# A change to a kernel

A Trainium2 kernel in raw Bass. Each change is traced through the code before it is run; then its result is given, and at the end why.

## The inputs

From the reference program:

~~~python
kernel_name = 'mk_flamingo_gated_d1_seqx_r8_c08eb0'
~~~

The reference program's inputs, by name, type and shape:

~~~text
x: float32 [64, 64, 128]
ctx_512: float32 [64, 64, 64]
g_xattn: float32 [1]
g_ffn: float32 [1]
L0_xattn_Wq: float32 [128, 128]
L0_xattn_bq: float32 [128]
L0_xattn_Wk: float32 [64, 128]
L0_xattn_bk: float32 [128]
L0_xattn_Wv: float32 [64, 128]
L0_xattn_bv: float32 [128]
L0_ffn_Wr: float32 [128, 8]
L0_ffn_br: float32 [8]
L0_ffn_W1: float32 [8, 128, 512]
L0_ffn_W2: float32 [8, 512, 128]
~~~

## The kernel

This version passes the check below. Parts that the changes do not touch are left out, as marked.

~~~python
from contextlib import ExitStack
import concourse.bass as bass
from concourse import mybir
P = 128
F32 = mybir.dt.float32
BF16 = mybir.dt.bfloat16
I32 = mybir.dt.int32
ALU = mybir.AluOpType
ACT = mybir.ActivationFunctionType
AX = mybir.AxisListType
LN_EPS = 1e-5
GT = 4
# ... lines 13 to 19 stand in the diff
    return g + 1 + CREDIT
def attention_moe(nc, x, ctx_in, g_xattn, g_ffn, Wq, bq, Wk, bk, Wv, bv, Wr, br, W1, W2, out):
    B, S, D = x.shape
    KD = ctx_in.shape[2]
    KA = KD + 1
    E, _, F = W1.shape
    N = B * S
    TILES = N // P
    NG = TILES // GT
    FC = F // P
    FFN_TILES = (N + E * (P - 1)) // P
    REGION = N + P
# ... lines 32 to 34 left out
    assert D == P and S == 64 and KD == 64 and GT * P == 512 and NG % 2 == 0 and NG > LEAD and F == 512
    assert (E - 1) * REGION // P < 256
    assert ROW == D + 4 and SPARE < E
    scratch = nc.dram_tensor("scratch", (E * REGION + SPARE * P, ROW), F32, kind="Internal").ap()
# ... lines 39 to 41 left out
    with ExitStack() as stack:
        def sb(name, shape, dt=F32):
            return stack.enter_context(nc.sbuf_tensor(name, shape, dt))
        def sem(name):
            return stack.enter_context(nc.semaphore(name))
        x_all = sb("x_all", [P, TILES * D])
        w1_sb = sb("w1_sb", [P, E * F])
        w2_sb = sb("w2_sb", [P, E * FC * D])
        wq_sb = sb("wq_sb", [P, D])
        wk_sb = sb("wk_sb", [KA, D])
        wv_sb = sb("wv_sb", [KA, D])
        wvg_sb = sb("wvg_sb", [KA, D + 1])
        bq_col = sb("bq_col", [P, 1])
        wr_sb = sb("wr_sb", [P, E])
        br_sb = sb("br_sb", [P, E])
        gates = sb("gates", [P, 2])
        tanh_gates = sb("tanh_gates", [P, 2])
        ident = sb("ident", [P, P])
# ... lines 60 to 66 stand in the diff
        wqT_sb = sb("wqT_sb", [P, D])
        wkT_sb = sb("wkT_sb", [P, KA])
# ... lines 69 to 74 stand in the diff
        stats1 = sb("stats1", [P, TILES, 6])
        stats2 = sb("stats2", [P, GT, 6])
        mv2 = [sb(f"mv2_{i}", [P, GT, 2]) for i in range(2)]
        xn = [sb(f"xn_{i}", [P, GT, D]) for i in range(2)]
        xnT = [sb(f"xnT_{i}", [P, GT * P]) for i in range(2)]
        ctxT = [sb(f"ctxT_{i}", [KA, GT * P]) for i in range(2)]
        qT = [sb(f"qT_{i}", [KA, GT * P]) for i in range(2)]
        rowmax = sb("rowmax", [P, GT])
        shifted = [sb(f"shifted_{i}", [P, GT, S]) for i in range(2)]
        probs = [sb(f"probs_{i}", [P, GT, P]) for i in range(2)]
# ... lines 85 to 96 stand in the diff
        onehot = [sb(f"onehot_{i}", [P, GT, E], BF16) for i in range(2)]
        group_sum = sb("group_sum", [P, E])
        so_far = [sb(f"so_far_{i}", [P, E], BF16) for i in range(2)]
        place_of = sb("place_of", [P, GT, E])
        pad_rows = sb("pad_rows", [P, ROW])
        multiples = sb("multiples", [1, E, TILES])
        tile_no = sb("tile_no", [1, TABLE * TW, E])
        tile_row = sb("tile_row", [1, TABLE * TW])
        ones_e = sb("ones_e", [1, E])
        counts = sb("counts", [1, E])
        pad_at = sb("pad_at", [1, E], I32)
        full = sb("full", [1, E, TILES])
# ... lines 109 to 117 left out
        tok = [sb(f"tok_{i}", [P, ROW]) for i in range(RING)]
        tokn = [sb(f"tokn_{i}", [P, D]) for i in range(2)]
        toknT = [sb(f"toknT_{i}", [P, P]) for i in range(2)]
        w1_now = [sb(f"w1_now_{i}", [P, F]) for i in range(2)]
        hT = [sb(f"hT_{i}", [P, F]) for i in range(2)]
        bank_xT = stack.enter_context(nc.psum_tensor("bank_xT", [P, 512], F32))
        bank_ctx = stack.enter_context(nc.psum_tensor("bank_ctx", [P, 512], F32))
        bank_q = stack.enter_context(nc.psum_tensor("bank_q", [P, 512], F32))
        bank_s = stack.enter_context(nc.psum_tensor("bank_s", [P, 512], F32))
        bank_p = stack.enter_context(nc.psum_tensor("bank_p", [P, 512], F32))
        bank_m = stack.enter_context(nc.psum_tensor("bank_m", [P, 512], F32))
        banks_o = stack.enter_context(nc.psum_tensor("banks_o", [P, 2, 512], F32))
        s_ps = bank_s[:, 0:GT * S].rearrange("p (t k) -> p t k", t=GT)
        lg_ps = bank_ctx[:, 0:GT * E].rearrange("p (t e) -> p t e", t=GT)
        pf_ps = bank_ctx[:, GT * E:2 * GT * E].rearrange("p (t e) -> p t e", t=GT)
# ... lines 133 to 139 stand in the diff
        x_in = [sem("x_in0"), sem("x_in1"), sem("x_in_rest")]
        ctx_in_sem = [sem("ctx_in0"), sem("ctx_in1")]
        attn_w_in, route_w_in, expert_w_in = sem("attn_w_in"), sem("route_w_in"), sem("expert_w_in")
# ... lines 143 to 167 stand in the diff
            sem("table_ready"), sem("pads_written"))
        pads_ready = sem("pads_ready")
        tok_in = [sem(f"tok_in{i}") for i in range(RING)]
        tok_out = [sem(f"tok_out{i}") for i in range(RING)]
        ffn_dve = tokn_ready, toknT_copied, y_added = stages("tokn_ready", "toknT_copied", "y_added")
        ffn_pe = toknT_done, h_done, y_done = stages("toknT_done", "h_done", "y_done")
        gelu_done, w1_copied = sem("gelu_done"), sem("w1_copied")
        def steps(eng, body):
            for k in range(LEAD):
                body(k, k // 2, k % 2)
# ... lines 178 to 185 stand in the diff
        def tiles(eng, body, iteration=None, last=None):
            with eng.Fori(0, LOOPS) as i:
                if iteration:
                    iteration(i)
                for u in range(RING):
                    body(i * RING + u, i, u)
            if last:
                last()
            for j in range(LOOPS * RING, FFN_TILES):
                body(j, LOOPS, j % RING)
        def give_credit(eng, sems):
            for s in sems:
                eng.sem_inc(s, CREDIT)
        def wait_apart(eng, s, count):
            eng.wait_ge(s, count)
            eng.sem_inc(wait_over, 1)
        block = stack.enter_context(nc.Block())
        @block.sync
        def _(sp):
            def load_x(g0, g1, which):
                sp.dma_start(x_all[:, g0 * GT * D:g1 * GT * D].rearrange("p (t d) -> p t d", d=D),
                             x_tok[:, g0 * GT:g1 * GT, :]).then_inc(x_in[which], 16)
            def load_ctx(g, p):
                sp.dma_start(ctx_sb[p][:, :, 0:KD], ctx_tok[:, bass.ds(g * GT, GT), :]).then_inc(ctx_in_sem[p], 16)
            def load_expert(e):
                sp.dma_start(w1_sb[:, bass.ds(e * F, F)], W1.rearrange("e p f -> p e f")[:, bass.ds(e, 1), :]
                             .rearrange("p a f -> p (a f)")).then_inc(expert_w_in, 16)
                sp.dma_start(w2_sb[:, bass.ds(e * F, F)].rearrange("p (c d) -> p c d", d=D),
                             W2.rearrange("e (c p) d -> p (e c) d", p=P)[:, bass.ds(e * FC, FC), :]
# ... lines 215 to 219 left out
            sp.dma_start(wk_sb[KD:KA, :], bk.rearrange("(a d) -> a d", a=1)).then_inc(attn_w_in, 16)
            sp.dma_start(wv_sb[0:KD, :], Wv).then_inc(attn_w_in, 16)
            sp.dma_start(wv_sb[KD:KA, :], bv.rearrange("(a d) -> a d", a=1)).then_inc(attn_w_in, 16)
# ... lines 223 to 226 left out
            load_x(2, NG, 2)
            load_ctx(1, 1)
            sp.dma_start(wr_sb[:], Wr).then_inc(route_w_in, 16)
            sp.dma_start(br_sb[:], br.partition_broadcast(P)).then_inc(route_w_in, 16)
            for e in range(E - NG + 2):
                load_expert(e)
            with sp.Fori(1, NG // 2) as i:
                for u in (0, 1):
                    g = i * 2 + u
                    sp.wait_ge(mix_done, nth(g - 2))
                    load_ctx(g, u)
                    load_expert(g + (E - NG))
            sp.wait_ge(pads_ready, 1)
            sp.dma_start(scratch[E * REGION:E * REGION + SPARE * P, :].rearrange("(t p) c -> p t c", p=P),
                         pad_rows[:].unsqueeze(1).broadcast_to([P, SPARE, ROW])).then_inc(spare_written, 16)
# ... lines 242 to 244 left out
            for e in range(E):
                at = sp.snap(regs[e], min_val=e * REGION, max_val=e * REGION + N)
                sp.dma_start(scratch[bass.ds(at, P), :], pad_rows[:]).then_inc(pads_written, 16)
# ... lines 248 to 252 left out
            def tile_rows(i, n):
                sp.reg_load(at_regs[0:n], tile_at[0:1, bass.ds(i * TW, n)])
                return [sp.snap(r, min_val=0, max_val=E * REGION + (SPARE - 1) * P) for r in at_regs[0:n]]
            def load_tile(at, u):
                sp.dma_start(tok[u][:], scratch[bass.ds(at, P), :]).then_inc(tok_in[u], 16)
            for u, at in enumerate(tile_rows(0, RING)):
                load_tile(at, u)
            with sp.Fori(1, LOOPS) as i:
                for u, at in enumerate(tile_rows(i, RING)):
                    sp.wait_ge(tok_out[u], i * 16)
                    load_tile(at, u)
            for u, at in enumerate(tile_rows(LOOPS, FFN_TILES - LOOPS * RING)):
                sp.wait_ge(tok_out[u], LOOPS * 16)
                load_tile(at, u)
            for u in range(RING):
                sp.wait_ge(tok_out[u], 16 * (LOOPS + (u < FFN_TILES - LOOPS * RING)))
        @block.gpsimd
        def _(pool):
            give_credit(pool, by_pool)
# ... lines 272 to 311 stand in the diff
                           allow_small_or_imprecise_dtypes=True)
            nc.gpsimd.iota(tile_row[:], [[RING * P, TABLE], [P, TW]], base=0, channel_multiplier=0,
                           allow_small_or_imprecise_dtypes=True)
            nc.gpsimd.iota(region_of[:], [[REGION, E]], base=0, channel_multiplier=0,
                           allow_small_or_imprecise_dtypes=True)
            nc.gpsimd.memset(ones_e[:], 1.0).then_inc(table_consts, 1)
            def norm2(g):
# ... lines 319 to 342 stand in the diff
                if g >= 1:
                    pool.wait_ge(rstd2_ready, nth(g - 1))
                    scatter_rows(g - 1)
            def scatter_tile(j, i, u):
                wait_apart(pool, y_added, nth(j))
                nc.gpsimd.indirect_dma_start(
                    out=out_tok, out_offset=bass.IndirectOffsetOnAxis(ap=tok[u][:, TOKEN:ROW].bitcast(I32), axis=0),
                    in_=tok[u][:, 0:D], in_offset=None, bounds_check=N - 1, oob_is_err=False).then_inc(tok_out[u], 16)
            tiles(pool, scatter_tile)
        @block.scalar
        def _(act):
            give_credit(act, by_act)
            act.sem_inc(gelu_done, CREDIT)
            act.wait_ge(attn_w_in, 16 * 8)
            nc.scalar.activation(tanh_gates[:], gates[:], ACT.Tanh).then_inc(gates_ready, 1)
            def body(k, i, u):
                def evacuate(dst, src, filled, freed, copied, g):
# ... lines 360 to 393 stand in the diff
                    act.wait_ge(qT_done, nth(k))
                    act.wait_ge(scores_done, nth(k - 2))
                    nc.scalar.activation(qT[u][:], bank_q[0:KA, :], ACT.Identity,
                                         bias=bqk_sb[:, 0:1]).then_inc(qT_copied, 1)
            act.wait_ge(folded_copied, 2)
            steps(act, body)
            def gelu(j, i, u):
                act.wait_ge(h_done, nth(j))
                act.wait_ge(y_done, nth(j - 2))
                nc.scalar.activation(hT[u % 2][:], h_ps[u % 2][:], ACT.Gelu).then_inc(gelu_done, 1)
            tiles(act, gelu)
        @block.vector
        def _(dve):
            give_credit(dve, by_dve)
            give_credit(dve, ffn_dve)
            def fold_weights():
                dve.wait_ge(attn_w_in, 16 * 8)
                dve.wait_ge(gates_ready, 1)
                nc.vector.tensor_scalar(wvg_sb[:, 0:D], wv_sb[:], tanh_gates[0:KA, 0:1], None, ALU.mult)
                nc.vector.memset(wvg_sb[0:KD, D:D + 1], 0.0)
                nc.vector.memset(wvg_sb[KD:KA, D:D + 1], 1.0).then_inc(wv_ready, 1)
                dve.wait_ge(wT_ready, 1)
                nc.vector.tensor_copy(wqT_sb[:], wT_ps)
                nc.vector.tensor_copy(wkT_sb[:], wkT_ps).then_inc(wT_copied, 1)
# ... lines 418 to 425 stand in the diff
                for t in range(2 * GT):
                    last = nc.vector.bn_stats(stats1[:, i * 2 * GT + t, :], x_of(i * 2, t))
                last.then_inc(bn1, 1)
                dve.wait_ge(bn1, i + 1)
# ... lines 430 to 445 stand in the diff
                dve.wait_ge(max_done, g + 1)
                dve.wait_ge(probs_ready, nth(g - 2))
# ... lines 448 to 472 stand in the diff
                    dve.wait_ge(routing, g * ROUTING + n)
                wide = [P, GT, E]
                dve.wait_ge(exp_ready, nth(g))
                link(nc.vector.tensor_scalar(one_plus[:], exp_neg[:], 1.0, None, ALU.add), 1)
                link(nc.vector.tensor_reduce(least[:], one_plus[:], AX.X, ALU.min), 2)
                link(nc.vector.tensor_tensor(is_max[:], one_plus[:], least[:].broadcast_to(wide), ALU.is_equal), 3)
                link(nc.vector.tensor_tensor(rank_max[:], is_max[:], first_wins[:], ALU.mult), 4)
                link(nc.vector.tensor_reduce(best[:], rank_max[:], AX.X, ALU.max), 5)
                dve.wait_ge(prefix_done, nth(g - 1))
# ... lines 482 to 493 stand in the diff
            def body(k, i, u):
# ... lines 495 to 509 stand in the diff
            dve.wait_ge(consts_ready, 3)
            steps(dve, body)
            table = [0]
            def link(ins):
                table[0] += 1
                ins.then_inc(table_step, 1)
                dve.wait_ge(table_step, table[0])
            deep = [1, TABLE * TW, E]
            dve.wait_ge(table_consts, 1)
            dve.wait_ge(counts_done, 1)
            link(nc.vector.tensor_copy(counts[:], cnt_ps[0:1, :]))
            nc.vector.tensor_tensor(pad_at[:], counts[:], region_of[:], ALU.add).then_inc(pad_at_ready, 1)
            link(nc.vector.tensor_tensor(full[:], counts[:].unsqueeze(2).broadcast_to([1, E, TILES]), multiples[:],
                                         ALU.is_gt))
            link(nc.vector.tensor_reduce(n_tiles[:], full[:], AX.X, ALU.add))
            link(nc.vector.tensor_tensor_scan(end_tile[:], ones_e[:], n_tiles[:], 0.0, ALU.mult, ALU.add))
            link(nc.vector.tensor_tensor(passed[:], end_tile[:].unsqueeze(1).broadcast_to(deep), tile_no[:], ALU.is_le))
            link(nc.vector.tensor_reduce(expert[:], passed[:], AX.X, ALU.add))
            link(nc.vector.tensor_tensor(passed_tiles[:], passed[:], n_tiles[:].unsqueeze(1).broadcast_to(deep), ALU.mult))
            link(nc.vector.tensor_reduce(first_tile[:], passed_tiles[:], AX.X, ALU.add))
            nc.vector.tensor_scalar(weights_at[:], expert[:], float(E - 1), float(F), ALU.min, ALU.mult)
            link(nc.vector.scalar_tensor_tensor(out=row_raw[:], in0=expert[:], scalar=float(REGION), in1=tile_row[:],
                                                op0=ALU.mult, op1=ALU.add))
            nc.vector.scalar_tensor_tensor(out=tile_at[:], in0=first_tile[:], scalar=float(-P), in1=row_raw[:],
                                           op0=ALU.mult, op1=ALU.add).then_inc(table_ready, 1)
# ... lines 535 to 542 stand in the diff
                nc.vector.tensor_copy(toknT[u % 2][:], tT_ps[u % 2]).then_inc(toknT_copied, 1)
            def copy_w1(u, at):
                nc.vector.tensor_copy(w1_now[u % 2][:], w1_sb[:, bass.ds(at, F)]).then_inc(w1_copied, 1)
            def residual2(j, u):
                dve.wait_ge(y_done, nth(j))
                nc.vector.scalar_tensor_tensor(out=tok[u][:, 0:D], in0=y_ps[u % 2], scalar=tok[u][:, SCALE:TOKEN],
                                               in1=tok[u][:, 0:D], op0=ALU.mult, op1=ALU.add).then_inc(y_added, 1)
            w_regs = [dve.alloc_register(f"wd{m}") for m in range(TW)]
            w_at = []
            def experts_of(i):
                dve.reg_load(w_regs, weights_at[0:1, bass.ds(i * TW, TW)])
                w_at[:] = [dve.snap(r, min_val=0, max_val=(E - 1) * F) for r in w_regs]
# ... lines 555 to 564 left out
            def tile(j, i, u):
                if not isinstance(j, int) or j + 2 < FFN_TILES:
                    copy_transposed(j + 2, u + 2)
                    copy_w1(u + 2, w_at[u + 2])
                if not isinstance(j, int) or j + 3 < FFN_TILES:
                    normalise_tile(j + 3, i + (u + 3) // RING, (u + 3) % RING)
                residual2(j, u)
            tiles(dve, tile, iteration=experts_of, last=lambda: experts_of(LOOPS))
        @block.tensor
        def _(pe):
            give_credit(pe, by_pe)
            give_credit(pe, ffn_pe)
            pe.wait_ge(consts_ready, 1)
            pe.wait_ge(attn_w_in, 16 * 8)
            nc.tensor.transpose(wT_ps, wq_sb[:], ident[:])
            nc.tensor.transpose(wkT_ps, wk_sb[:], ident[0:KA, 0:KA]).then_inc(wT_ready, 1)
# ... lines 581 to 591 stand in the diff
                pe.wait_ge(ctxT_copied, nth(g))
                pe.wait_ge(shifted_ready, nth(g - 1))
                for t in range(GT):
                    for b in range(2):
                        cols = slice(t * P + b * S, t * P + b * S + S)
                        last = nc.tensor.matmul(s_ps[b * S:b * S + S, t, :], qT[p][:, cols], ctxT[p][:, cols],
                                                start=True, stop=True)
                last.then_inc(scores_done, 1)
            def prefix(g, p):
                pe.wait_ge(onehot_ready, nth(g))
                nc.tensor.matmul(pf_ps, before[:], onehot[p][:], start=True, stop=False)
                for t in range(GT - 1):
                    nc.tensor.matmul(pf_ps[:, t + 1:GT, :], ones_b[:],
                                     onehot[p][:, t:t + 1, :].broadcast_to([P, GT - 1 - t, E]),
                                     start=False, stop=False)
                nc.tensor.matmul(pf_ps, ones_b[:], region_part[:], start=False, stop=False)
                nc.tensor.matmul(pf_ps, ones_b[:], so_far[p][:].unsqueeze(1).broadcast_to([P, GT, E]),
# ... lines 609 to 643 stand in the diff
                    last.then_inc(mix_done, 1)
                if live(k, 0):
# ... lines 646 to 664 stand in the diff
            w_regs = [pe.alloc_register(f"w{m}") for m in range(RING)]
            w_at = []
            def experts_of(i):
                pe.reg_load(w_regs, weights_at[0:1, bass.ds(i * TW, RING)])
                w_at[:] = [pe.snap(r, min_val=0, max_val=(E - 1) * F) for r in w_regs]
            def transpose_tile(j, u):
                pe.wait_ge(tokn_ready, nth(j))
                pe.wait_ge(toknT_copied, nth(j - 2))
                nc.tensor.transpose(tT_ps[u % 2], tokn[u % 2][:], ident[:]).then_inc(toknT_done, 1)
            def up(j, u):
                pe.wait_ge(toknT_copied, nth(j))
                pe.wait_ge(w1_copied, j + 1)
                pe.wait_ge(gelu_done, nth(j - 2))
                for c in range(FC):
                    last = nc.tensor.matmul(h_ps[u % 2][:, c * P:(c + 1) * P], w1_now[u % 2][:, c * P:(c + 1) * P],
                                            toknT[u % 2][:], start=True, stop=True)
                last.then_inc(h_done, 1)
            def down(j, u, at):
                pe.wait_ge(gelu_done, nth(j))
                pe.wait_ge(y_added, nth(j - 2))
                for c in range(FC):
                    last = nc.tensor.matmul(y_ps[u % 2], hT[u % 2][:, c * P:(c + 1) * P],
                                            w2_sb[:, bass.ds(at + c * D, D)], start=(c == 0), stop=(c == FC - 1))
                last.then_inc(y_done, 1)
# ... lines 689 to 694 left out
            def tile(j, i, u):
                if not isinstance(j, int) or j + 2 < FFN_TILES:
                    transpose_tile(j + 2, u)
                if not isinstance(j, int) or j + 1 < FFN_TILES:
                    up(j + 1, u + 1)
                down(j, u, w_at[u])
            tiles(pe, tile, iteration=experts_of, last=lambda: experts_of(LOOPS))
# ... lines 702 to 719 left out
~~~

## The check

Each version is built for the chip and then run in the instruction-level simulator with its race detector on. The run must end, and the outputs must be finite and agree with the reference within bounds. A version can fail by a data race, a semaphore race, a deadlock, NaN or inf, wrong values, a read of memory that it has not written, or a refusal by the build. The simulator fills memory that was never written with NaN and refuses most reads of bytes that still belong to an earlier tile. The race detector takes semaphore waits and drains, with what follows from them, as order. Queue order serves between TensorE's matmuls and transposes, except in the row-tile case below; on another engine it does not order a compute instruction's write after an earlier compute instruction's read, whatever the distance. It also counts as data races, when nothing orders them, two engines on one PSUM bank and 32-partition quadrant, reads included; two matmuls from different row tiles of one tiling mode into one bank and quadrant; and two Pool instructions in which different Q7 cores both read or both write the same 16 partitions, the cores being counted from each operand's start partition. A wait on an engine's compute instruction covers its earlier compute instructions. Most reads of SBUF or PSUM bytes last written under another tensor's name are refused, padding included.

## Change 1, to the kernel above

~~~diff
--- before.py
+++ after.py
@@ -13,7 +13,7 @@
 CREDIT = 2
 LEAD = 4
 RING = 6
-SHIFT, RSTD, SCALE, TOKEN, ROW = 128, 129, 130, 131, 132
+MEAN, RSTD, SCALE, TOKEN, ROW = 128, 129, 130, 131, 132
 def nth(g, last=None):
     if isinstance(g, int):
         g = max(g if last is None else min(g, last), -CREDIT)
@@ -60,7 +60,7 @@
         before = sb("before", [P, P], BF16)
         ones_b = sb("ones_b", [P, P], BF16)
         minus_half = sb("minus_half", [P, 2 * GT])
-        first_row = sb("first_row", [P, P])
+        averaging = sb("averaging", [P, P])
         region_part = sb("region_part", [P, GT, E], BF16)
         region_of = sb("region_of", [1, E])
         first_wins = sb("first_wins", [P, GT, E])
@@ -69,6 +69,7 @@
         mv1 = sb("mv1", [P, TILES, 2])
         rows = sb("rows", [P, TILES, ROW])
         row_at = sb("row_at", [P, TILES], I32)
+        wr_centred = sb("wr_centred", [P, E])
         wqk_sb = sb("wqk_sb", [P, KA])
         bqk_sb = sb("bqk_sb", [KA, 1])
         ctx_sb = [sb(f"ctx_{i}", [P, GT, KA]) for i in range(2)]
@@ -85,12 +86,14 @@
         probsT = [sb(f"probsT_{i}", [P, GT * P]) for i in range(2)]
         mixT = [sb(f"mixT_{i}", [KA, GT * P]) for i in range(2)]
         inv_sum = sb("inv_sum", [P, 2, GT // 2, 1])
-        x2n = [sb(f"x2n_{i}", [P, GT, D]) for i in range(2)]
-        x2nT = [sb(f"x2nT_{i}", [P, GT * P]) for i in range(2)]
+        x2 = [sb(f"x2_{i}", [P, GT, D]) for i in range(2)]
+        x2T = [sb(f"x2T_{i}", [P, GT * P]) for i in range(2)]
+        scaled = sb("scaled", [P, GT, E])
+        logits = sb("logits", [P, GT, E])
         exp_neg = sb("exp_neg", [P, GT, E])
         one_plus = sb("one_plus", [P, GT, E])
         least = sb("least", [P, GT, 1])
-        route_max = [sb(f"route_max_{i}", [P, GT, 1]) for i in range(2)]
+        route_max = sb("route_max", [P, GT, 1])
         is_max = sb("is_max", [P, GT, E])
         rank_max = sb("rank_max", [P, GT, E])
         best = sb("best", [P, GT, 1])
@@ -133,7 +136,7 @@
         cnt_ps = bank_ctx[:, 0:E]
         o_ps = banks_o[:, :, 0:2 * (D + 1)].rearrange("p b (t c) -> p b t c", c=D + 1)
         wT_ps, wkT_ps = bank_p[:, 0:D], bank_p[:, D:D + KA]
-        wqk_ps, bqk_ps = bank_m[:, 0:KA], bank_m[0:KA, KA:KA + 1]
+        wqk_ps, bqk_ps, wr_mean_ps = bank_m[:, 0:KA], bank_m[0:KA, KA:KA + 1], bank_m[:, D:D + E]
         tT_ps = [bank_xT[:, 0:P], bank_ctx[:, 0:P]]
         h_ps = [bank_q, bank_p]
         y_ps = [banks_o[:, 0, 0:D], banks_o[:, 1, 0:D]]
@@ -143,25 +146,27 @@
         zeroed, consts_ready, ids_ready, table_consts = (
             sem("zeroed"), sem("consts_ready"), sem("ids_ready"), sem("table_consts"))
         gates_ready, wv_ready = sem("gates_ready"), sem("wv_ready")
+        wr_mean_done, wr_ready = sem("wr_mean_done"), sem("wr_ready")
         wT_ready, wT_copied, folded, folded_copied = (
             sem("wT_ready"), sem("wT_copied"), sem("folded"), sem("folded_copied"))
         def stages(*names):
             return [sem(n) for n in names]
-        by_dve = xn_ready, shifted_ready, x2_ready, ln2_stats, onehot_ready, placed = stages(
-            "xn_ready", "shifted_ready", "x2_ready", "ln2_stats", "onehot_ready", "placed")
-        by_act = x2n_ready, xnT_copied, ctxT_copied, qT_copied, probs_ready, probsT_copied, mixT_copied, x2nT_copied, \
-            exp_ready = stages("x2n_ready", "xnT_copied", "ctxT_copied", "qT_copied", "probs_ready", "probsT_copied",
-                               "mixT_copied", "x2nT_copied", "exp_ready")
-        by_pe = xnT_done, ctxT_done, qT_done, scores_done, probsT_done, mix_done, attn_done, x2nT_done, \
+        by_dve = shifted_ready, x2_ready, ln2_stats, logits_ready, onehot_ready, placed = stages(
+            "shifted_ready", "x2_ready", "ln2_stats", "logits_ready", "onehot_ready", "placed")
+        by_act = xn_ready, xnT_copied, ctxT_copied, qT_copied, probs_ready, probsT_copied, mixT_copied, x2T_copied, \
+            exp_ready = stages("xn_ready", "xnT_copied", "ctxT_copied", "qT_copied", "probs_ready", "probsT_copied",
+                               "mixT_copied", "x2T_copied", "exp_ready")
+        by_pe = xnT_done, ctxT_done, qT_done, scores_done, probsT_done, mix_done, attn_done, x2T_done, \
             logits_done, prefix_done = stages("xnT_done", "ctxT_done", "qT_done", "scores_done", "probsT_done",
-                                              "mix_done", "attn_done", "x2nT_done", "logits_done", "prefix_done")
-        by_pool = rstd2_ready, scale_ready = stages("rstd2_ready", "scale_ready")
-        ln1_stats, rstd1_ready = sem("ln1_stats"), sem("rstd1_ready")
+                                              "mix_done", "attn_done", "x2T_done", "logits_done", "prefix_done")
+        by_pool = (rstd2_ready,) = stages("rstd2_ready")
+        ln1_stats, norm1_ready = sem("ln1_stats"), sem("norm1_ready")
         scattered = sem("scattered")
-        bn1, bn2, max_done, sums_done, routing = (
-            sem("bn1"), sem("bn2"), sem("max_done"), sem("sums_done"), sem("routing"))
+        bn1, bn2, aggregated, max_done, sums_done, scaled_done, routing, place_done = (
+            sem("bn1"), sem("bn2"), sem("aggregated"), sem("max_done"), sem("sums_done"), sem("scaled_done"),
+            sem("routing"), sem("place_done"))
         ROUTING = 8
-        eps1, eps2, pow2 = sem("eps1"), sem("eps2"), sem("pow2")
+        eps1, pow1 = sem("eps1"), sem("pow1")
         wait_over, spare_written = sem("wait_over"), sem("spare_written")
         counts_done, counts_copied, pad_at_ready, table_step, table_ready, pads_written = (
             sem("counts_done"), sem("counts_copied"), sem("pad_at_ready"), sem("table_step"),
@@ -178,8 +183,10 @@
             with eng.Fori(LEAD // 2, NG // 2) as i:
                 for u in (0, 1):
                     body(i * 2 + u, i, u)
-            for k in range(NG, NG + 3):
+            for k in range(NG, NG + 4):
                 body(k, k // 2, k % 2)
+        def x_of(g, t):
+            return x_all[:, bass.ds(g * (GT * D) + t * D, D)]
         def live(k, lag):
             return not isinstance(k, int) or 0 <= k - lag < NG
         LOOPS = FFN_TILES // RING
@@ -272,40 +279,41 @@
             nc.gpsimd.memset(ident[:], 0.0).then_inc(zeroed, 1)
             nc.gpsimd.memset(minus_half[:], -0.5)
             nc.gpsimd.memset(before[:], 0.0)
-            nc.gpsimd.memset(first_row[:], 0.0).then_inc(zeroed, 1)
+            nc.gpsimd.memset(averaging[:], 1.0 / D).then_inc(zeroed, 1)
             pool.wait_ge(zeroed, 1)
             nc.gpsimd.affine_select(out=ident[:], in_=ident[:], compare_op=ALU.not_equal, fill=1.0, base=0,
                                     pattern=[[-1, P]], channel_multiplier=1)
             nc.gpsimd.memset(ctx_sb[0][:, :, KD:KA], 1.0)
             nc.gpsimd.memset(ctx_sb[1][:, :, KD:KA], 1.0).then_inc(consts_ready, 1)
-            def rstd1(i):
-                var = mv1[:, i * 2 * GT:(i + 1) * 2 * GT, 1:2]
+            def norm1(i):
+                mean, var = (mv1[:, i * 2 * GT:(i + 1) * 2 * GT, c:c + 1] for c in (0, 1))
                 pool.wait_ge(ln1_stats, i + 1)
                 nc.gpsimd.tensor_scalar(var, var, LN_EPS, None, ALU.add).then_inc(eps1, 1)
                 pool.wait_ge(eps1, i + 1)
-                nc.gpsimd.tensor_tensor(var, var, minus_half[:].unsqueeze(2), ALU.pow).then_inc(rstd1_ready, 1)
-            rstd1(0)
+                nc.gpsimd.tensor_scalar(mean, mean, -1.0, None, ALU.mult)
+                nc.gpsimd.tensor_tensor(var, var, minus_half[:].unsqueeze(2), ALU.pow).then_inc(pow1, 1)
+                pool.wait_ge(pow1, i + 1)
+                nc.gpsimd.tensor_tensor(mean, mean, var, ALU.mult).then_inc(norm1_ready, 1)
+            norm1(0)
             nc.gpsimd.memset(probs[0][:], 0.0)
             nc.gpsimd.memset(probs[1][:], 0.0).then_inc(consts_ready, 1)
-            rstd1(1)
+            norm1(1)
             pool.wait_ge(zeroed, 2)
             nc.gpsimd.affine_select(out=before[:], in_=before[:], compare_op=ALU.is_ge, fill=1.0, base=0,
                                     pattern=[[-1, P]], channel_multiplier=1)
-            nc.gpsimd.affine_select(out=first_row[:], in_=first_row[:], compare_op=ALU.not_equal, fill=1.0, base=0,
-                                    pattern=[[0, P]], channel_multiplier=1)
             nc.gpsimd.memset(ones_b[:], 1.0)
             nc.gpsimd.memset(so_far[0][:], 0.0)
             nc.gpsimd.iota(region_part[:], [[0, GT], [REGION // P, E]], base=0, channel_multiplier=0,
                            allow_small_or_imprecise_dtypes=True)
             nc.gpsimd.iota(first_wins[:], [[0, GT], [-1, E]], base=E, channel_multiplier=0,
                            allow_small_or_imprecise_dtypes=True).then_inc(consts_ready, 1)
-            rstd1(2)
+            norm1(2)
             nc.gpsimd.iota(rows[:, :, TOKEN:ROW].bitcast(I32), [[P, TILES]], base=0, channel_multiplier=1
                            ).then_inc(ids_ready, 1)
             nc.gpsimd.memset(pad_rows[:, 0:TOKEN], 0.0)
             nc.gpsimd.iota(pad_rows[:, TOKEN:ROW].bitcast(I32), [[0, 1]], base=N,
                            channel_multiplier=0).then_inc(pads_ready, 1)
-            rstd1(3)
+            norm1(3)
             nc.gpsimd.iota(multiples[:], [[0, E], [P, TILES]], base=0, channel_multiplier=0,
                            allow_small_or_imprecise_dtypes=True)
             nc.gpsimd.iota(tile_no[:], [[RING, TABLE], [1, TW], [0, E]], base=0, channel_multiplier=0,
@@ -319,24 +327,15 @@
                 mean, var = mv2[g % 2][:, :, 0:1], mv2[g % 2][:, :, 1:2]
                 rstd = rows[:, g * GT:(g + 1) * GT, RSTD:SCALE]
                 pool.wait_ge(ln2_stats, nth(g))
-                nc.gpsimd.tensor_scalar(var, var, LN_EPS, None, ALU.add).then_inc(eps2, 1)
-                nc.gpsimd.tensor_scalar(mean, mean, -1.0, None, ALU.mult)
-                pool.wait_ge(eps2, g + 1)
-                nc.gpsimd.tensor_tensor(rstd, var, minus_half[:, 0:GT].unsqueeze(2), ALU.pow).then_inc(pow2, 1)
-                pool.wait_ge(pow2, g + 1)
-                nc.gpsimd.tensor_tensor(rows[:, g * GT:(g + 1) * GT, SHIFT:RSTD], mean, rstd,
-                                        ALU.mult).then_inc(rstd2_ready, 1)
+                nc.gpsimd.tensor_copy(rows[:, g * GT:(g + 1) * GT, MEAN:RSTD], mean)
+                nc.gpsimd.tensor_tensor(rstd, var, minus_half[:, 0:GT].unsqueeze(2), ALU.pow).then_inc(rstd2_ready, 1)
             def scatter_rows(g):
                 pool.wait_ge(placed, nth(g))
-                nc.gpsimd.tensor_scalar(rows[:, g * GT:(g + 1) * GT, SCALE:TOKEN], route_max[g % 2][:],
-                                        tanh_gates[:, 1:2], None, ALU.mult).then_inc(scale_ready, 1)
-                pool.wait_ge(scale_ready, nth(g))
                 for t in range(g * GT, (g + 1) * GT):
                     nc.gpsimd.indirect_dma_start(
                         out=scratch, out_offset=bass.IndirectOffsetOnAxis(ap=row_at[:, t:t + 1], axis=0),
                         in_=rows[:, t, :], in_offset=None).then_inc(scattered, 16)
             pool.wait_ge(ids_ready, 1)
-            pool.wait_ge(gates_ready, 1)
             for g in range(NG + 1):
                 if g < NG:
                     norm2(g)
@@ -360,34 +359,35 @@
                     act.wait_ge(filled, nth(g))
                     act.wait_ge(freed, nth(g - 2))
                     nc.scalar.copy(dst, src).then_inc(copied, 1)
+                def normalise1(g, p):
+                    act.wait_ge(norm1_ready, g // 2 + 1 if isinstance(g, int) else NG // 2)
+                    act.wait_ge(xnT_done, nth(g - 2))
+                    mv_flat = mv1[:].rearrange("p t c -> p (t c)")
+                    for t in range(GT):
+                        def stat(c):
+                            return mv_flat[:, bass.ds(g * (GT * 2) + (t * 2 + c), 1)]
+                        last = nc.scalar.activation(xn[p][:, t, :], x_of(g, t), ACT.Identity, bias=stat(0),
+                                                    scale=stat(1))
+                    last.then_inc(xn_ready, 1)
                 v = 1 - u
                 if live(k, 3):
-                    act.wait_ge(rstd2_ready, nth(k - 3))
-                    act.wait_ge(x2nT_done, nth(k - 5))
-                    for t in range(GT):
-                        def row(a, b):
-                            return rows[:].rearrange("p t c -> p (t c)")[
-                                :, bass.ds((k - 3) * (GT * ROW) + (t * ROW + a), b - a)]
-                        last = nc.scalar.activation(x2n[v][:, t, :], row(0, D), ACT.Identity,
-                                                    bias=row(SHIFT, RSTD), scale=row(RSTD, SCALE))
-                    last.then_inc(x2n_ready, 1)
+                    evacuate(x2T[v][:], bank_m[:], x2T_done, logits_done, x2T_copied, k - 3)
                 if live(k, 1):
                     act.wait_ge(shifted_ready, nth(k - 1))
                     act.wait_ge(probsT_done, nth(k - 3))
                     nc.scalar.activation(probs[v][0:S, :, 0:S], shifted[v][0:S], ACT.Exp)
                     nc.scalar.activation(probs[v][S:P, :, S:P], shifted[v][S:P], ACT.Exp).then_inc(probs_ready, 1)
                 if live(k, 0):
-                    evacuate(ctxT[u][:], bank_ctx[0:KA, :], ctxT_done, scores_done, ctxT_copied, k)
-                if live(k, 3):
-                    evacuate(x2nT[v][:], bank_xT[:], x2nT_done, logits_done, x2nT_copied, k - 3)
+                    normalise1(k, u)
                 if live(k, 1):
                     evacuate(probsT[v][:], bank_p[:], probsT_done, mix_done, probsT_copied, k - 1)
+                if live(k, 3):
+                    act.wait_ge(logits_ready, nth(k - 3))
+                    act.wait_ge(onehot_ready, nth(k - 4))
+                    nc.scalar.activation(exp_neg[:], logits[:], ACT.Exp, scale=-1.0).then_inc(exp_ready, 1)
                 if live(k, 0):
                     evacuate(xnT[u][:], bank_xT[:], xnT_done, qT_done, xnT_copied, k)
-                if live(k, 3):
-                    act.wait_ge(logits_done, nth(k - 3))
-                    act.wait_ge(onehot_ready, nth(k - 4))
-                    nc.scalar.activation(exp_neg[:], lg_ps, ACT.Exp, scale=-1.0).then_inc(exp_ready, 1)
+                    evacuate(ctxT[u][:], bank_ctx[0:KA, :], ctxT_done, scores_done, ctxT_copied, k)
                 if live(k, 1):
                     evacuate(mixT[v][:], bank_m[0:KA, :], mix_done, attn_done, mixT_copied, k - 1)
                 if live(k, 0):
@@ -418,8 +418,9 @@
                 dve.wait_ge(folded, 1)
                 nc.vector.tensor_copy(wqk_sb[:], wqk_ps).then_inc(folded_copied, 1)
                 nc.vector.tensor_copy(bqk_sb[:], bqk_ps).then_inc(folded_copied, 1)
-            def x_of(g, t):
-                return x_all[:, bass.ds(g * (GT * D) + t * D, D)]
+                dve.wait_ge(route_w_in, 32)
+                dve.wait_ge(wr_mean_done, 1)
+                nc.vector.tensor_tensor(wr_centred[:], wr_sb[:], wr_mean_ps, ALU.subtract).then_inc(wr_ready, 1)
             def layer_stats1(i):
                 for a in (0, 1) if i == 0 else (2,):
                     dve.wait_ge(x_in[a], 16)
@@ -430,16 +431,6 @@
                 for t in range(2 * GT):
                     last = nc.vector.bn_aggr(mv1[:, i * 2 * GT + t, :], stats1[:, i * 2 * GT + t, :])
                 last.then_inc(ln1_stats, 1)
-            def normalise1(g, p):
-                dve.wait_ge(rstd1_ready, g // 2 + 1 if isinstance(g, int) else NG // 2)
-                dve.wait_ge(xnT_done, nth(g - 2))
-                mv_flat = mv1[:].rearrange("p t c -> p (t c)")
-                for t in range(GT):
-                    def stat(c):
-                        return mv_flat[:, bass.ds(g * (GT * 2) + (t * 2 + c), 1)]
-                    last = nc.vector.tensor_scalar(xn[p][:, t, :], x_of(g, t), stat(0), stat(1),
-                                                   ALU.subtract, ALU.mult)
-                last.then_inc(xn_ready, 1)
             def softmax_shift(g, p):
                 dve.wait_ge(scores_done, nth(g))
                 nc.vector.tensor_reduce(rowmax[:], s_ps, AX.X, ALU.max).then_inc(max_done, 1)
@@ -448,25 +439,41 @@
                 nc.vector.tensor_tensor(shifted[p][:], s_ps, rowmax[:].unsqueeze(2).broadcast_to([P, GT, S]),
                                         ALU.subtract).then_inc(shifted_ready, 1)
             def residual1(g, p):
-                def x2_of(t):
-                    return rows[:].rearrange("p t c -> p (t c)")[:, bass.ds(g * (GT * ROW) + t * ROW, D)]
                 dve.wait_ge(attn_done, nth(g))
+                dve.wait_ge(x2T_done, nth(g - 2))
                 nc.vector.reciprocal(inv_sum[:], o_ps[:, :, :, D:D + 1]).then_inc(sums_done, 1)
                 dve.wait_ge(sums_done, g + 1)
                 for t in range(GT):
                     last = nc.vector.scalar_tensor_tensor(
-                        out=x2_of(t), in0=o_ps[:, t // 2, t % 2, 0:D],
+                        out=x2[p][:, t, :], in0=o_ps[:, t // 2, t % 2, 0:D],
                         scalar=inv_sum[:, t // 2, t % 2, :], in1=x_of(g, t), op0=ALU.mult, op1=ALU.add)
                 last.then_inc(x2_ready, 1)
-                wait_apart(dve, x2_ready, nth(g))
+            def layer_stats2(g, p):
+                dve.wait_ge(x2_ready, nth(g))
                 for t in range(GT):
-                    last = nc.vector.bn_stats(stats2[:, t, :], x2_of(t))
+                    last = nc.vector.bn_stats(stats2[:, t, :], x2[p][:, t, :])
                 last.then_inc(bn2, 1)
+                nc.vector.tensor_copy(rows[:, bass.ds(g * GT, GT), 0:D], x2[p][:])
                 wait_apart(dve, bn2, g + 1)
                 wait_apart(dve, rstd2_ready, nth(g - 2))
                 for t in range(GT):
                     last = nc.vector.bn_aggr(mv2[p][:, t, :], stats2[:, t, :])
-                last.then_inc(ln2_stats, 1)
+                last.then_inc(aggregated, 1)
+                dve.wait_ge(aggregated, g + 1)
+                nc.vector.tensor_scalar(mv2[p][:, :, 1:2], mv2[p][:, :, 1:2], LN_EPS, None, ALU.add
+                                        ).then_inc(ln2_stats, 1)
+            def column(g, c):
+                return rows[:, bass.ds(g * GT, GT), c:c + 1]
+            def route_logits(g):
+                wide = [P, GT, E]
+                dve.wait_ge(logits_done, nth(g))
+                dve.wait_ge(rstd2_ready, nth(g))
+                nc.vector.tensor_tensor(scaled[:], lg_ps, column(g, RSTD).broadcast_to(wide), ALU.mult
+                                        ).then_inc(scaled_done, 1)
+                dve.wait_ge(scaled_done, g + 1)
+                dve.wait_ge(exp_ready, nth(g - 1))
+                nc.vector.tensor_tensor(logits[:], scaled[:], br_sb[:].unsqueeze(1).broadcast_to(wide), ALU.add
+                                        ).then_inc(logits_ready, 1)
             def choose(g, p):
                 def link(ins, n):
                     ins.then_inc(routing, 1)
@@ -482,12 +489,13 @@
                 link(nc.vector.tensor_tensor(onehot[p][:], rank_max[:], best[:].broadcast_to(wide), ALU.is_equal), 6)
                 link(nc.vector.tensor_reduce(group_sum[:], onehot[p][:].rearrange("p t e -> p e t"), AX.X, ALU.add), 7)
                 nc.vector.tensor_tensor(so_far[1 - p][:], so_far[p][:], group_sum[:], ALU.add).then_inc(onehot_ready, 1)
-                dve.wait_ge(scale_ready, nth(g - 2))
-                nc.vector.reciprocal(route_max[p][:], least[:])
+                nc.vector.reciprocal(route_max[:], least[:]).then_inc(routing, 1)
+                dve.wait_ge(routing, g * ROUTING + 8)
+                nc.vector.tensor_scalar(column(g, SCALE), route_max[:], tanh_gates[:, 1:2], None, ALU.mult)
             def place_rows(g, p):
                 dve.wait_ge(prefix_done, nth(g))
-                nc.vector.tensor_tensor(place_of[:], pf_ps, onehot[p][:], ALU.mult).then_inc(routing, 1)
-                dve.wait_ge(routing, g * ROUTING + 8)
+                nc.vector.tensor_tensor(place_of[:], pf_ps, onehot[p][:], ALU.mult).then_inc(place_done, 1)
+                dve.wait_ge(place_done, g + 1)
                 with nc.allow_low_precision(reason="whole numbers below 2**24 are exact"):
                     nc.vector.tensor_reduce(row_at[:, bass.ds(g * GT, GT)], place_of[:], AX.X, ALU.add
                                             ).then_inc(placed, 1)
@@ -495,15 +503,18 @@
                 v = 1 - u
                 if live(k, 1):
                     softmax_shift(k - 1, v)
-                if live(k, 0):
-                    normalise1(k, u)
+                if live(k, 4):
+                    place_rows(k - 4, u)
                 if isinstance(k, int) and k + 2 < NG // 2:
                     layer_stats1(k + 2)
                 if live(k, 2):
                     residual1(k - 2, u)
                 if live(k, 3):
+                    route_logits(k - 3)
+                if live(k, 2):
+                    layer_stats2(k - 2, u)
+                if live(k, 3):
                     choose(k - 3, v)
-                    place_rows(k - 3, v)
             layer_stats1(0)
             layer_stats1(1)
             fold_weights()
@@ -535,8 +546,8 @@
             def normalise_tile(j, i, u):
                 dve.wait_ge(tok_in[u], i * 16 + 16)
                 dve.wait_ge(toknT_done, nth(j - 2))
-                nc.vector.tensor_scalar(tokn[u % 2][:], tok[u][:, 0:D], tok[u][:, RSTD:SCALE], tok[u][:, SHIFT:RSTD],
-                                        ALU.mult, ALU.add).then_inc(tokn_ready, 1)
+                nc.vector.tensor_scalar(tokn[u % 2][:], tok[u][:, 0:D], tok[u][:, MEAN:RSTD], tok[u][:, RSTD:SCALE],
+                                        ALU.subtract, ALU.mult).then_inc(tokn_ready, 1)
             def copy_transposed(j, u):
                 dve.wait_ge(toknT_done, nth(j))
                 dve.wait_ge(h_done, nth(j - 2))
@@ -581,11 +592,14 @@
             pe.wait_ge(wT_copied, 1)
             nc.tensor.matmul(wqk_ps, wqT_sb[:], wkT_sb[:], start=True, stop=True)
             nc.tensor.matmul(bqk_ps, wkT_sb[:], bq_col[:], start=True, stop=True).then_inc(folded, 1)
+            pe.wait_ge(route_w_in, 32)
+            pe.wait_ge(zeroed, 2)
+            nc.tensor.matmul(wr_mean_ps, averaging[:], wr_sb[:], start=True, stop=True).then_inc(wr_mean_done, 1)
             pe.wait_ge(folded_copied, 2)
             pe.wait_ge(wv_ready, 1)
             def transposes(dst, src, done):
                 for t in range(GT):
-                    last = nc.tensor.transpose(dst[:, t * P:(t + 1) * P], src[:, t, :], ident[:])
+                    last = nc.tensor.transpose(dst[:, t * P:(t + 1) * P], src[t], ident[:])
                 last.then_inc(done, 1)
             def scores(g, p):
                 pe.wait_ge(qT_copied, nth(g))
@@ -609,35 +623,41 @@
                                  start=False, stop=True).then_inc(prefix_done, 1)
             def body(k, i, u):
                 v = 1 - u
-                if live(k, 0):
-                    pe.wait_ge(ctx_in_sem[u], i * 16 + 16)
-                    pe.wait_ge(placed, nth(k - 4))
-                    transposes(bank_ctx[0:KA, :], ctx_sb[u], ctxT_done)
                 if live(k, 3):
-                    pe.wait_ge(x2n_ready, nth(k - 3))
-                    pe.wait_ge(xnT_copied, nth(k - 1, NG - 1))
-                    transposes(bank_xT, x2n[v], x2nT_done)
+                    pe.wait_ge(x2_ready, nth(k - 3))
+                    pe.wait_ge(mixT_copied, nth(k - 2, NG - 1))
+                    transposes(bank_m, [x2[v][:, t, :] for t in range(GT)], x2T_done)
+                if live(k, 2):
+                    pe.wait_ge(mixT_copied, nth(k - 2))
+                    pe.wait_ge(x2_ready, nth(k - 3))
+                    for t in range(GT):
+                        last = nc.tensor.matmul(o_ps[:, t // 2, t % 2, :], mixT[u][:, t * P:(t + 1) * P], wvg_sb[:],
+                                                start=True, stop=True)
+                    last.then_inc(attn_done, 1)
+                if live(k, 4):
+                    prefix(k - 4, u)
                 if live(k, 1):
                     pe.wait_ge(probs_ready, nth(k - 1))
                     pe.wait_ge(probsT_copied, nth(k - 2))
-                    transposes(bank_p, probs[v], probsT_done)
+                    transposes(bank_p, [probs[v][:, t, :] for t in range(GT)], probsT_done)
+                if live(k, 3):
+                    pe.wait_ge(x2T_copied, nth(k - 3))
+                    pe.wait_ge(placed, nth(k - 4))
+                    pe.wait_ge(ctxT_copied, nth(k - 1, NG - 1))
+                    for t in range(GT):
+                        last = nc.tensor.matmul(lg_ps[:, t, :], x2T[v][:, t * P:(t + 1) * P], wr_centred[:],
+                                                start=(t == 0), stop=(t == GT - 1))
+                    last.then_inc(logits_done, 1)
                 if live(k, 0):
                     pe.wait_ge(xn_ready, nth(k))
-                    pe.wait_ge(x2nT_copied, nth(k - 3))
-                    transposes(bank_xT, xn[u], xnT_done)
-                if live(k, 3):
-                    pe.wait_ge(x2nT_copied, nth(k - 3))
-                    pe.wait_ge(placed, nth(k - 4))
-                    pe.wait_ge(ctxT_copied, nth(k, NG - 1))
-                    nc.tensor.matmul(lg_ps, first_row[:], br_sb[:].unsqueeze(1).broadcast_to([P, GT, E]),
-                                     start=True, stop=False)
-                    for t in range(GT):
-                        last = nc.tensor.matmul(lg_ps[:, t, :], x2nT[v][:, t * P:(t + 1) * P], wr_sb[:],
-                                                start=False, stop=(t == GT - 1))
-                    last.then_inc(logits_done, 1)
+                    pe.wait_ge(xnT_copied, nth(k - 1))
+                    transposes(bank_xT, [xn[u][:, t, :] for t in range(GT)], xnT_done)
+                    pe.wait_ge(ctx_in_sem[u], i * 16 + 16)
+                    pe.wait_ge(logits_ready, nth(k - 3))
+                    transposes(bank_ctx[0:KA, :], [ctx_sb[u][:, t, :] for t in range(GT)], ctxT_done)
                 if live(k, 1):
                     pe.wait_ge(probsT_copied, nth(k - 1))
-                    pe.wait_ge(mixT_copied, nth(k - 2))
+                    pe.wait_ge(x2T_copied, nth(k - 3, NG - 1))
                     for t in range(GT):
                         last = nc.tensor.matmul(bank_m[0:KA, t * P:(t + 1) * P], ctx_sb[v][:, t, :],
                                                 probsT[v][:, t * P:(t + 1) * P], start=True, stop=True)
@@ -646,19 +666,9 @@
                     pe.wait_ge(xnT_copied, nth(k))
                     pe.wait_ge(qT_copied, nth(k - 1))
                     nc.tensor.matmul(bank_q[0:KA, :], wqk_sb[:], xnT[u][:], start=True, stop=True).then_inc(qT_done, 1)
-                if live(k, 1):
-                    pe.wait_ge(mixT_copied, nth(k - 1))
-                    pe.wait_ge(x2_ready, nth(k - 2))
-                    for t in range(GT):
-                        last = nc.tensor.matmul(o_ps[:, t // 2, t % 2, :], mixT[v][:, t * P:(t + 1) * P], wvg_sb[:],
-                                                start=True, stop=True)
-                    last.then_inc(attn_done, 1)
-                if live(k, 0):
                     scores(k, u)
-                if live(k, 3):
-                    prefix(k - 3, v)
             pe.wait_ge(consts_ready, 3)
-            pe.wait_ge(route_w_in, 32)
+            pe.wait_ge(wr_ready, 1)
             steps(pe, body)
             pe.wait_ge(placed, nth(NG - 1))
             nc.tensor.matmul(cnt_ps, ones_b[:], so_far[NG % 2][:], start=True, stop=True).then_inc(counts_done, 1)
~~~

### Trace

1. Hunks in order.
 - Constants: SHIFT becomes MEAN.
 - Buffers: `first_row` becomes `averaging`; `wr_centred`, `scaled`, `logits` are new; `x2n/x2nT` become `x2/x2T`; `route_max` becomes single.
 - PSUM: `wr_mean_ps` = `bank_m[:, D:D+E]`, beside `wqk_ps` and `bqk_ps`.
 - Semaphores: the stage lists are regrouped; `wr_mean_done`, `wr_ready`, `aggregated`, `scaled_done`, `place_done`, `pow1`, `logits_ready` are new.
 - `steps` runs one more trip (NG..NG+3).
 - Pool: `norm1` makes -mean*rstd; `norm2` copies the mean and takes the power; the scale product leaves Pool.
 - ACT: takes `normalise1`; the x2T evacuation now reads `bank_m`; `exp_neg` reads SBUF `logits`.
 - DVE: `wr_centred`, `residual1` into `x2`, `layer_stats2`, `route_logits`, scale in `choose`, `place_rows` at lag 4.
 - FFN: normalise by subtract and multiply.
 - PE: `wr_mean_ps` matmul in the prologue; body reordered; wait on `wr_ready`.

2. Arithmetic. `norm1`: eps is added, then mean *= -1, var = var^-0.5 (inc `pow1`), mean*var after the `pow1` wait. The wait on the power covers the earlier negation. ACT computes rstd*x + (-mean*rstd), which is the layer norm. The logits are rstd * x2·(Wr - column mean) + br; `averaging` holds 1/128 everywhere, so each row of `wr_mean_ps` is the column mean. The FFN subtracts MEAN and multiplies RSTD, matching the columns Pool writes. Values agree.

3. Does the lag-4 order deadlock? Take a middle trip k=5.
 - PE x2T(2) needs `x2_ready` of 2 and `mixT_copied` of 3, both from trip 4.
 - attn(3) follows; prefix(1) needs `onehot_ready` of 1, from DVE trip 4.
 - logits(2) needs x2T_copied(2), ACT's first act in trip 5, and placed(1). DVE reaches placed(1) after softmax_shift(4), which needs scores(4), PE trip 4.
 - ctxT(5) needs logits_ready(2); DVE gets there after residual1(3), whose attn(3) is already issued on PE.
 - rstd2(2) needs ln2_stats(2) from DVE trip 4, and Pool's preceding scatter(0) needs placed(0), also trip 4.
 - ACT exp_neg(2) needs logits_ready(2), and precedes the xnT and ctxT evacuations, on which nothing earlier depends.
 The wait graph has no cycle. At k=0..3 the negative groups clamp to count 1, met by CREDIT=2. At k=NG+3 only place_rows(NG-1) and prefix(NG-1) are live.

4. `bank_ctx` in the body: could prefix(k-4) meet ACT's evacuation of ctxT(k-1)? scores(k-1) in the previous trip has `pe.wait_ge(ctxT_copied, nth(g))`, so PE has passed that copy. logits(k-3) waits `placed` of k-4, so DVE has finished with `pf_ps`; ctxT(k) waits `logits_ready` of k-3, so `lg_ps` is read.

5. `bank_m` in the body: x2T(k-3) waits `mixT_copied` of k-2; mix(k-1) waits `x2T_copied` of k-3. ACT reads and PE writes alternate. The `o_ps` banks are freed by `x2_ready` of k-3.

6. `bank_m` in the prologue. PE:
 - `nc.tensor.matmul(wqk_ps, ...)`, `nc.tensor.matmul(bqk_ps, ...).then_inc(folded, 1)`
 - `pe.wait_ge(route_w_in, 32)`, `pe.wait_ge(zeroed, 2)`
 - `nc.tensor.matmul(wr_mean_ps, averaging[:], wr_sb[:], ...)`
 - only then `pe.wait_ge(folded_copied, 2)`.
 DVE meanwhile: `dve.wait_ge(folded, 1)`, `tensor_copy(wqk_sb[:], wqk_ps)`, `tensor_copy(bqk_sb[:], bqk_ps)`.
 Does anything order the two copies with the new matmul? The copies wait only for the fold. The matmul waits only for the route weights' DMAs and Pool's early memsets.

7. Could those waits carry the order? `zeroed` is raised by Pool's first memsets, which wait for no copy. `route_w_in` comes from SP's queue, whose printed commands before the route loads wait for nothing; a few SP lines there are not printed. `wr_mean_done` orders matmul before the later subtract, not before the copies, which precede it on DVE. `folded_copied` is awaited on PE after the matmul. In the printed lines, nothing puts the copies before the matmul or after it.

8. Is it the same bank and quadrant? `wqk_ps` is columns 0..64 of `bank_m` on 128 partitions; `bqk_ps` is column 65 on partitions 0..64; `wr_mean_ps` is columns 128..128+E on all 128 partitions. One 2 KiB bank of 512 fp32, all four quadrants. The Trainium skill says that a TensorE write with a VectorE read in one bank and quadrant collides even at disjoint columns, and that the chip does not arbitrate. The check counts this as a data race. The bytes are disjoint, so the bank rule alone makes the fault.

9. Remaining places.
 - `rows` read by the scatter: `placed` of g follows, on DVE, the wait on `rstd2_ready` of g, so Pool's MEAN and RSTD writes are covered; the row copy and SCALE precede `placed` on DVE.
 - `x2[p]` reuse: `x2T_done` of g-2 for PE, and the `aggregated` wait covers the bn_stats and row-copy reads.
 - `mv2[p]` reuse: `rstd2_ready` of g-2.
 - `so_far[1-p]` rewritten: choose waits `prefix_done` of g-1.
 - `routing` counts seven links and the reciprocal, 8 = ROUTING.
 - `logits` reuse: `exp_ready` of g-1.
 - `tanh_gates` on DVE: `gates_ready` awaited in `fold_weights`.
 - No GpSimd operand is in PSUM.

10. Weighing: the body pipeline and the values hold. The fault is the prologue: the `wr_mean_ps` matmul and DVE's `wqk_ps` and `bqk_ps` copies share `bank_m`, with no wait between them. It sits before the main loop, on every schedule as an unordered pair. The forecast is a data race through a PSUM bank conflict; the remaining doubt is the few unprinted SP lines.

Verdict before the run: it fails with a data race (chance of passing: 9 in 100).

### Result

The version failed with a data race.

~~~text
PsumBankConflict: PSUM bank conflict (core 0): DVE READ(bank_m) and the earlier PE WRITE(bank_m) both use PSUM bank 5, partitions 0-31, and nothing orders them: the earlier instruction is PE instruction #5 and engine DVE is only synchronized with PE instructions through #4.
Prior Instruction I-1890 :  PE Matmult wait:S[zeroed]>=2 out=[dt.float32@bank_m_set+128:[[512, 128], [1, 8]]] in=[dt.float32@wr_sb_set:[[8, 128], [1, 8]], dt.float32@averaging_set:[[128, 128], [1, 128]]] start_tensor_calc=True stop_tensor_calc=True tile_size=(128, 128) tile_position=(0, 0)  update:S[wr_mean_done]++1
Current Instruction I-1075 : DVE TensorCopy wait:S[folded]>=1 out=[dt.float32@wqk_sb_set:[[65, 128], [1, 65]]] in=[dt.float32@bank_m_set:[[512, 128], [1, 65]]]  update:S[folded_copied]++1
~~~

## Trying a fix

Steps 6 to 8 found this fault: PE instruction #5 is the `wr_mean_ps` matmul, the DVE read is the `wqk_ps` copy, and DVE's `folded` wait reaches only PE #4. PE must await `folded_copied` before that matmul, which covers both copies.

~~~diff
--- before.py
+++ after.py
@@ -593,8 +593,8 @@
             nc.tensor.matmul(wqk_ps, wqT_sb[:], wkT_sb[:], start=True, stop=True)
             nc.tensor.matmul(bqk_ps, wkT_sb[:], bq_col[:], start=True, stop=True).then_inc(folded, 1)
+            pe.wait_ge(folded_copied, 2)
             pe.wait_ge(route_w_in, 32)
             pe.wait_ge(zeroed, 2)
             nc.tensor.matmul(wr_mean_ps, averaging[:], wr_sb[:], start=True, stop=True).then_inc(wr_mean_done, 1)
-            pe.wait_ge(folded_copied, 2)
             pe.wait_ge(wv_ready, 1)
             def transposes(dst, src, done):
~~~

Both copies out of `bank_m` now finish before the matmul writes it, and the subtract still follows `wr_mean_done`. DVE raises `folded_copied` before it awaits `wr_mean_done`, so the moved wait closes no cycle. `wr_ready` keeps the later writes to `bank_m` behind the subtract. What remains is a fault in the rearranged main loop that the early stop hid; the waits read there cover the reuse of banks and buffers, so a pass is likely. Chance of passing: 86 in 100.

The patched version passed the check.

The run confirms that the check accepts the new order and that no second fault shows in the patched version, which was not run on a chip. The patch cures the fault: `wr_mean_ps` keeps its place, and its matmul now waits for the two copies. Placing it in `bank_s`, first written by `scores` in the main loop, would be another mend; no run tried that.

## Why change 1 failed

The PSUM page of the Trainium skill decides the case: a TensorE write and a VectorE read that overlap in one bank and quadrant raise `PSUM_COLLISION`, even at disjoint columns, and readers mostly get wrong data. Before the change, the next PE write to `bank_m` came after `pe.wait_ge(folded_copied, 2)`. On a chip the copy could read wrong data whenever the two overlap in time; this was not run on one.

The trace in hindsight. The forecast was right. Steps 6 to 8 decided it.

Step 3 is false in "the negative groups clamp to count 1": `nth` returns 1 for group -2 and below but 2 for group -1; CREDIT=2 meets both, so its conclusion stands. Step 8's "128..128+E" goes one column too far if read like its "0..64": the message shows 8 columns, 128 to 135. Step 7 leaned on SP lines left out; the message settles that doubt, since it has the matmul as the earlier instruction and says "nothing orders them". That the body pipeline and values hold is supported by the patched version passing with those lines unchanged.

To carry over. When a matmul is given spare columns of a PSUM bank, check that every other engine's access to that bank and quadrant is ordered before or after it by waits or drains, or by what follows from them; disjoint columns do not help.
